# A change to a kernel

A Trainium2 kernel in raw Bass. Each change is traced through the code before it is run; then its result is given, and at the end why.

## The inputs

From the reference program:

~~~python
kernel_name = 'mk_gps_d1_gnn_r8_305a37'
~~~

The reference program's inputs, by name, type and shape:

~~~text
x: float32 [12500, 256]
src: int32 [200000]
dst: int32 [200000]
L0_gnn_weight: float32 [256, 256]
L0_gnn_attn_l: float32 [4, 64]
L0_gnn_attn_r: float32 [4, 64]
L0_mix_Wq: float32 [256, 256]
L0_mix_Wk: float32 [256, 256]
L0_mix_Wv: float32 [256, 256]
L0_mix_Wm: float32 [256, 256]
L0_mix_W1: float32 [512, 512]
L0_mix_W2: float32 [512, 256]
L0_mix_g1: float32 [256]
L0_mix_b1: float32 [256]
L0_mix_g2: float32 [256]
L0_mix_b2: float32 [256]
L0_ffn_sW1: float32 [256, 256]
L0_ffn_sb1: float32 [256]
L0_ffn_sW2: float32 [256, 128]
L0_ffn_sb2: float32 [128]
L0_ffn_sW3: float32 [128, 256]
L0_ffn_sb3: float32 [256]
L0_ffn_eW1: float32 [4, 256, 128]
L0_ffn_eb1: float32 [4, 128]
L0_ffn_eW2: float32 [4, 128, 64]
L0_ffn_eb2: float32 [4, 64]
L0_ffn_eW3: float32 [4, 64, 256]
L0_ffn_eb3: float32 [4, 256]
L0_ffn_gW: float32 [256, 4]
L0_ffn_gb: float32 [4]
~~~

## The kernel

This version passes the check below. Parts that the changes do not touch are left out, as marked.

~~~python
from contextlib import ExitStack
import concourse.bass as bass
from concourse import mybir
F32 = mybir.dt.float32
F32R = mybir.dt.float32r
I32 = mybir.dt.int32
ALU = mybir.AluOpType
ACT = mybir.ActivationFunctionType
AXX = mybir.AxisListType.X
N_NODES = 12500
C = 256
HEADS, HEAD_CH = 4, 64
MIX_HEADS, MIX_CH = 8, 32
EXPERTS, TOPK = 4, 2
LN_EPS, ATT_EPS = 1e-5, 1e-6
P = 128
R = 125
T = 4
GR = R * T
NG = N_NODES // GR
CK = C // P
BANK = 512
XT_W = C + HEADS
XA_W = XT_W + HEADS
KX_W = C + 2
W_AT, W_TOTAL = {}, 0
# ... lines 27 to 30 left out
def gps_layer(nc, A):
    ctx = ExitStack()
    with ctx:
        def sb(name, shape, dt=F32, stack=ctx):
            return stack.enter_context(nc.sbuf_tensor(name, shape, dt))
        sems = {}
        def sem(name):
            if name not in sems:
                sems[name] = ctx.enter_context(nc.semaphore("s_" + name))
            return sems[name]
        def need(eng, name, count):
            if not (isinstance(count, int) and count <= 0):
                eng.wait_ge(sem(name), count)
        table_xt = nc.dram_tensor("table_xt", [N_NODES, XT_W], F32)
        table_al = nc.dram_tensor("table_al", [N_NODES, HEADS], F32)
# ... lines 46 to 77 left out
        rs = [sb(f"rs_{n}", [R, T]) for n in "xmyzv"]
        nm = [sb(f"nm_{n}", [R, T]) for n in "xmyzv"]
        veps = [sb(f"veps_{n}", [R, T]) for n in "xmyzv"]
        nmean = [sb(f"nmean_{n}", [R, T]) for n in "xmyzv"]
        LX, LM, LY, LZ = (0, 4), 1, 2, 3
# ... lines 83 to 88 left out
        row_n = sb("row_n", [R, T, C])
# ... lines 90 to 93 left out
        w_raw = sb("w_raw", [P, W_TOTAL], stack=ctx1)
# ... lines 95 to 107 left out
        xn1 = [sb(f"xn1_{n}", [R, T, C], stack=ctx1) for n in range(2)]
# ... lines 109 to 120 left out
        row_z = sb("row_z", [R, T, C])
        base = sb("base", [R, T, C])
        xmid = [sb(f"xmid{n}", [R, T, C]) for n in range(2)]
        qf = sb("qf", [P, CK, GR])
# ... lines 125 to 143 left out
        soft = sb("soft", [R, 2, T, 4])
# ... lines 145 to 151 left out
        psum = ctx.enter_context(nc.psum_tensor("psum", [P, 8, BANK], F32))
        def colT(b, n=None):
            return psum[:, b, 0:GR] if n is None else psum[:, b:b + n, 0:GR]
        def rowt(b, j, w=C):
            return psum[0:R, b + j // 2, (j % 2) * C:(j % 2) * C + w]
        def rows4(b):
            return psum[0:R, b:b + 2, :].rearrange("p b (j n) -> p (b j) n", j=2)
        def wslice(t, name, chunk, lo=0, n=None):
            at, cols = W_AT[name]
            at += chunk * cols + lo
            return t[:, at:at + (cols if n is None else n)]
        def split_mm(pe, out, w, x, first, last):
            (wh, wl), (xh, xl) = w, x
            pe.matmul(out, wh, xh, start=first, stop=False)
            pe.matmul(out, wh, xl, start=False, stop=False)
            return pe.matmul(out, wl, xh, start=False, stop=last)
        block = ctx.enter_context(nc.Block())
        def steps(eng, step, first, last):
            turns = (last - first) // 2
            with eng.Fori(first, first + 2 * turns, 2) as i:
                step(i, first % 2)
                step(i + 1, (first + 1) % 2)
            for i in range(first + 2 * turns, last):
                step(i, i % 2)
        def dma16(v, par):
            return 16 * (v // 2 + 1) if isinstance(v, int) else 8 * (v - par) + 16
        def load_idx(sp, v, par):
            sp.dma_start(idx[par][:, 0, :], src_rows[v]).then_inc(sem(f"idx{par}"), 16)
            sp.dma_start(idx[par][:, 1, :], dst_rows[v]).then_inc(sem(f"idx{par}"), 16)
        def wr(name, chunks):
            at, cols = W_AT[name]
            return w_raw[:, at:at + chunks * cols].rearrange("p (c n) -> p c n", c=chunks)
        def rows_of(name):
            return A[name].rearrange("(c p) n -> p c n", p=P)
        def column(name):
            return A[name].rearrange("(c p) -> p c", p=P)
# ... lines 188 to 217 left out
        def enter_phase2(eng):
            for name in ("p1_pe", "p1_act", "p1_dve", "p1_pool", "tables"):
                need(eng, name, 1)
        @block.sync
        def _(sp):
            def load_x(v, par, prefix):
                sp.dma_start(xb[par][:], x_rows[v]).then_inc(sem(f"{prefix}{par}"), 16)
            load_x(0, 0, "x")
            for to, of in first_loads:
                sp.dma_start(to, of).then_inc(sem("w_first"), 16)
            load_x(1, 1, "x")
            need(sp, "xn1", 1)
            load_x(2, 0, "x")
            need(sp, "zeroed", 1)
            for to, of in later_loads:
                sp.dma_start(to, of, allow_slow_non_contiguous=True).then_inc(sem("w_later"), 16)
            def phase1(v, par):
                if not isinstance(v, int) or v + 3 < NG:
                    need(sp, "xn1", v + 2)
                    load_x(v + 3, 1 - par, "x")
                elif v + 2 <= NG:
                    need(sp, "xn1", v + 2)
                    load_x((v + 3) % 2, (v + 3) % 2, "y")
                    load_idx(sp, (v + 3) % 2, (v + 3) % 2)
                need(sp, "xts", 2 * (v + 1))
                sp.dma_start(xt_rows[v], xts[par][:, :, 0:XT_W]).then_inc(sem(f"tab{par}"), 16)
                sp.dma_start(al_rows[v], xts[par][:, :, XT_W:XA_W]).then_inc(sem(f"tab{par}"), 16)
            steps(sp, phase1, 0, NG - 5)
            for v in range(NG - 5, NG):
                phase1(v, v % 2)
            need(sp, "tab0", 32 * ((NG + 1) // 2))
            need(sp, "tab1", 32 * (NG // 2))
            sp.nop().then_inc(sem("tables"), 1)
            enter_phase2(sp)
            def phase2(i, par, a=True, c=True, more=True):
                if a and more:
                    need(sp, "gath", 128 * (i + 1))
                    load_idx(sp, i + 2, par)
                if c:
                    need(sp, "out", i - 1)
                    sp.dma_start(out_rows[i - 2], xmid[par][:]).then_inc(sem(f"st{par}"), 16)
                if a and more:
                    need(sp, "t", i + 1)
                    load_x(i + 2, par, "y")
            phase2(0, 0, c=False)
            phase2(1, 1, c=False)
            steps(sp, phase2, 2, NG - 2)
            for i in range(NG - 2, NG + 2):
                phase2(i, i % 2, a=i < NG, more=False)
            need(sp, "st0", 16 * ((NG + 1) // 2))
            need(sp, "st1", 16 * (NG // 2))
        @block.tensor
        def _(pe):
            def transposes(src, b, done):
                for c in range(CK):
                    for j in range(T):
                        last = pe.transpose(psum[:, b + c, j * R:(j + 1) * R], src[:, j, c * P:(c + 1) * P],
                                            ident[0:R, 0:R])
                last.then_inc(sem(done), 1)
            def tile(t, c, j):
                return t[:, c, j * R:(j + 1) * R]
            def p1_transpose(v, par):
                need(pe, "xn1", v + 1)
                need(pe, "x1T", v)
                transposes(xn1[par], 0, "x1t")
            def p1_k(v, par):
                need(pe, "x1T", v + 1)
                need(pe, "kf", v)
                for j in range(T):
                    for c in range(CK):
                        last = split_mm(pe, rowt(2, j), (tile(x1T_hi[par], c, j), tile(x1T_lo[par], c, j)),
                                        (wk_hi[:, c, :], wk_lo[:, c, :]), c == 0, c == CK - 1)
                last.then_inc(sem("k_mm"), 1)
            def p1_table(v, par, pair):
                need(pe, "xts", 2 * v + pair)
                for j in (2 * pair, 2 * pair + 1):
                    for c in range(CK):
                        last = split_mm(pe, psum[0:R, 4 + j % 2, 0:XA_W],
                                        (tile(x1T_hi[par], c, j), tile(x1T_lo[par], c, j)),
                                        (wx_hi[:, c, :], wx_lo[:, c, :]), c == 0, c == CK - 1)
                last.then_inc(sem("xt_mm"), 1)
            def p1_kx(v, par, pair, first=False, last=False):
                if pair == 0:
                    need(pe, "k_split", v + 1)
                    need(pe, "x_split", v + 1)
                for j in (2 * pair, 2 * pair + 1):
                    for q in range(CK):
                        end = split_mm(pe, psum[:, 6 + q, 0:KX_W],
                                       (k_hi[par][:, j, q * P:(q + 1) * P], k_lo[par][:, j, q * P:(q + 1) * P]),
                                       (xr_hi[par][:, j, :], xr_lo[par][:, j, :]),
                                       first and j == 0, last and j == T - 1)
                if pair == 1:
                    end.then_inc(sem("kx"), 1)
            def phase1(v, par, kx=True, more=True):
                p1_k(v, par)
                if more:
                    p1_transpose(v + 1, 1 - par)
                for pair in range(2):
                    p1_table(v, par, pair)
                    if kx:
                        p1_kx(v - 1, 1 - par, pair, first=isinstance(v, int) and v == 1)
            def hidden(name, chunk, o, b, x, n=CK):
                for c in range(n):
                    last = split_mm(pe, colT(b), (wslice(w_hi, name, chunk + c, o * P, P),
                                                  wslice(w_lo, name, chunk + c, o * P, P)),
                                    (x[0][:, c, :], x[1][:, c, :]), c == 0, c == n - 1)
                return last
            def p2_transpose_x(i):
                need(pe, "x_norm", i + 1)
                transposes(row_n, 2, "xt2")
            def p2_q(i):
                need(pe, "xT", i + 1)
                for q in range(CK):
                    last = hidden("Wq", 0, q, 6 + q, (xT_hi, xT_lo))
                last.then_inc(sem("q_mm"), 1)
            need(pe, "ident", 1)
            p1_transpose(0, 0)
            need(pe, "w_split1", 1)
            phase1(0, 0, kx=False)
# ... lines 337 to 365 left out
            last.then_inc(sem("p1_pe"), 1)
            def w1_part(half, o, b, x):
                for c in range(CK):
                    k = 2 * half + c
                    last = split_mm(pe, colT(b), (wslice(w_hi, "W1", k, o * P, P), wslice(w_lo, "W1", k, o * P, P)),
                                    (x[0][:, c, :], x[1][:, c, :]), k == 0, k == 3)
                return last
            def w2_pair(i, pair, c):
                if pair == 0:
                    need(pe, "h_lo", 2 * i)
                if c:
                    need(pe, *(("s1_relu", 2 * (i - 1)), ("e1_relu", 4 * (i - 2) + 1))[pair])
                for j in (2 * pair, 2 * pair + 1):
                    for k in range(4):
                        last = split_mm(pe, rowt(0, j), (tile(h_hi, k, j), tile(h_lo, k, j)),
                                        (wslice(w_hi, "W2", k), wslice(w_lo, "W2", k)), k == 0, k == 3)
                last.then_inc(sem("w2"), 1)
            def phase2(i, par, a=True, b=True, c=True, started=False):
                xT, mT, zT = (xT_hi, xT_lo), (mT_hi, mT_lo), (z_hi, z_lo)
                if b:
                    need(pe, "m_norm", i)
                    need(pe, "y", i - 1)
                    transposes(row_n, 0, "mt")
                    w1_part(0, 2, 6, xT)
                    w1_part(0, 3, 7, xT)
                    need(pe, "mT", i)
                    for o in range(2):
                        w1_part(1, o, 4 + o, mT).then_inc(sem("h_mm"), 1)
                if c:
                    need(pe, "z_norm", i - 1)
                    if not b:
                        need(pe, "y", i - 1)
                    transposes(row_z, 0, "zt")
                if b:
                    for o in range(2, 4):
                        w1_part(1, o, 4 + o, mT).then_inc(sem("h_mm"), 1)
                if a and not started:
                    need(pe, "out", i - 2)
                    p2_transpose_x(i)
                if c:
                    need(pe, "zT", i - 1)
                    if b:
                        need(pe, "h_relu", 4 * (i - 1) + 1)
                    else:
                        need(pe, "e2g", i - 2)
                    for k, x in enumerate((z_hi, z_lo)):
# ... lines 412 to 414 left out
                    if b:
                        need(pe, "h_relu", 4 * (i - 1) + 2)
                    hidden("sW1", 0, 0, 5, zT).then_inc(sem("s1_mm"), 1)
                    hidden("sW1", 0, 1, 0, zT).then_inc(sem("s1_mm"), 1)
# ... lines 419 to 466 left out
                            last = split_mm(pe, colT(2 + q), (wslice(w_hi, "eW2", e), wslice(w_lo, "eW2", e)),
                                            (e1_hi[:, e, :], e1_lo[:, e, :]), m == 0, m == 1)
                        last.then_inc(sem("e2_mm"), 1)
                    need(pe, "scaleT", i + 1)
                    need(pe, "s2_relu", i - 1)
                    for q in range(2):
                        last = pe.matmul(colT(4 + q), gate_sel[:, q, :], scaleT[:], start=True, stop=True)
                    last.then_inc(sem("gb"), 1)
                if a:
                    need(pe, "qz", i + 1)
                    for j in range(T):
                        for q in range(CK):
                            last = split_mm(pe, rowt(6, j), (tile(z_hi, q, j), tile(z_lo, q, j)),
                                            (g_hi[:, q, :], g_lo[:, q, :]), q == 0, q == CK - 1)
                        if j % 2:
                            last.then_inc(sem("m_mm"), 1)
                    if c:
                        need(pe, "e2g", i - 1)
                    elif b:
                        need(pe, "h_relu", 4 * (i - 1) + 2)
                    w1_part(0, 0, 4, xT)
                    w1_part(0, 1, 5, xT)
                if c:
                    need(pe, "s2_lo", i - 1)
                    need(pe, "e2_relu", 2 * (i - 1))
                    for j in range(T):
                        out = rowt(2, j)
                        pe.matmul(out, scaleT[:, j * R:(j + 1) * R], out_bias[:], start=True, stop=False)
                        split_mm(pe, out, (s2_hi[:, j * R:(j + 1) * R], s2_lo[:, j * R:(j + 1) * R]),
                                 (wslice(w_hi, "sW3", 0), wslice(w_lo, "sW3", 0)), False, False)
                        if j == 0:
# ... lines 498 to 504 left out
            phase2(1, 1, c=False)
            phase2(2, 0)
            steps(pe, phase2, 3, NG)
            phase2(NG, NG % 2, a=False)
            phase2(NG + 1, (NG + 1) % 2, a=False, b=False)
        @block.scalar
        def _(act):
            def normalize(out, src, which, done):
                for j in range(T):
                    last = act.activation(out[:, j, :], src(j), ACT.Identity,
                                          bias=nm[which][:, j:j + 1], scale=rs[which][:, j:j + 1])
                last.then_inc(sem(done), 1)
            def p1_norm(v, par):
                need(act, "rs_x1", v + 1)
                need(act, "x1t", v - 1)
                need(act, "x_split", v - 1)
                normalize(xn1[par], lambda j: xb[par][:, j, :], LX[par], "xn1")
            def p1_copyT(v, par):
                need(act, "x1t", v + 1)
                need(act, "xt_mm", 2 * (v - 1))
                act.activation(x1T_hi[par][:], colT(0, 2), ACT.Copy).then_inc(sem("x1T_hi"), 1)
            def phase1(v, par, more=2):
                need(act, "k_mm", v + 1)
                need(act, "k_split", v)
                act.activation(kf[:], rows4(2), ACT.Exp).then_inc(sem("k_exp"), 1)
                if more >= 1:
                    p1_copyT(v + 1, 1 - par)
                for pair in range(2):
                    need(act, "xt_mm", 2 * v + pair + 1)
                    if pair == 0:
                        need(act, f"tab{par}", 2 * dma16(v - 2, par))
                    act.activation(xts[par][:, 2 * pair:2 * pair + 2, :], psum[0:R, 4:6, 0:XA_W],
                                   ACT.Copy).then_inc(sem("xts"), 1)
                if more >= 2:
                    p1_norm(v + 2, par)
            p1_norm(0, 0)
            p1_norm(1, 1)
            p1_copyT(0, 0)
            phase1(0, 0)
            phase1(1, 1)
            steps(act, phase1, 2, NG - 3)
            need(act, "w_later", 16 * len(later_loads))
            for v in range(NG - 3, NG):
                phase1(v, v % 2, more=NG - 1 - v)
                if v == NG - 2:
                    need(act, "w2_mean", 1)
                    for k in range(4):
                        act.activation(wslice(w_hi, "W2", k), wslice(w_raw, "W2", k), ACT.Identity,
                                       bias=w2_nmean[:, k:k + 1])
                if v == NG - 1:
                    for c in range(CK):
                        act.activation(wslice(w_hi, "W1", 2 + c), wslice(w_raw, "W1", 2 + c), ACT.Identity,
                                       scale=g1_col[:, c:c + 1])
                lo, hi = plain_parts[v - (NG - 3)]
                act.activation(w_hi[:, lo:hi], w_raw[:, lo:hi], ACT.Copy).then_inc(sem("w_hi"), 1)
            def p2_norm_x(i, par):
                need(act, "rs_x", i + 1)
                normalize(row_n, lambda j: xb[par][:, j, :], LX[par], "x_norm")
            def p2_copy_xT(i):
                need(act, "xt2", i + 1)
                act.activation(xT_hi[:], colT(2, 2), ACT.Copy).then_inc(sem("xT_hi"), 1)
            p2_norm_x(0, 0)
            p2_copy_xT(0)
            need(act, "kxt_mm", 1)
            act.activation(kxT[:], psum[:, 4:6, 0:C], ACT.Copy).then_inc(sem("kxT"), 1)
            need(act, "p1_pe", 1)
            act.activation(g_hi[:], psum[:, 5, :].rearrange("p (q n) -> p q n", q=CK), ACT.Copy).then_inc(sem("g_hi"), 1)
            act.nop().then_inc(sem("p1_act"), 1)
            def relu_split(out, hi, b, bias, count, mm, done):
                need(act, mm, count)
                act.activation(out, colT(b), ACT.Relu, bias=bias)
                act.activation(hi, colT(b), ACT.Relu, bias=bias).then_inc(sem(done), 1)
            def soft_part(a, c):
                return soft[:, 0 if c else 1:2 if a else 1, :, :]
            def phase2(i, par, a=True, b=True, c=True, started=False):
                if b:
                    need(act, "mt", i)
                    act.activation(mT_hi[:], colT(0, 2), ACT.Copy).then_inc(sem("mT_hi"), 1)
                if c:
                    need(act, "rs_z", i - 1)
                    need(act, "zt", i - 2)
                    normalize(row_z, lambda j: xmid[par][:, j, :], LZ, "z_norm")
                if a and not started:
                    if b:
                        need(act, "mt", i)
                    p2_norm_x(i, par)
                if b:
                    need(act, "e2_lo", i - 2)
                for o in range(2):
                    if b:
                        relu_split(relu[0][:, o, :], h_hi[:, o, :], 4 + o, h_bias[:, o:o + 1],
                                   4 * (i - 1) + o + 1, "h_mm", "h_relu")
                    if c and o == 0:
                        need(act, "zt", i - 1)
                        act.activation(z_hi[:], colT(0, 2), ACT.Copy).then_inc(sem("z_hi"), 1)
                if b:
                    need(act, "e1_lo", 2 * (i - 2))
                    for o in range(2, 4):
                        relu_split(relu[1][:, o - 2, :], h_hi[:, o, :], 4 + o, h_bias[:, o:o + 1],
                                   4 * (i - 1) + o + 1, "h_mm", "h_relu")
                if a and not started:
                    p2_copy_xT(i)
                if c:
                    need(act, "lt", i - 1)
                    act.activation(logits[:], colT(4), ACT.Identity, bias=gate_bias[:, 0:1]).then_inc(sem("lts"), 1)
                    need(act, "s2_lo", i - 2)
                    for o in range(2):
                        relu_split(relu[2][:, o, :], s1_hi[:, o, :], 5 if o == 0 else 0, s1_bias[:, o:o + 1],
                                   2 * (i - 2) + o + 1, "s1_mm", "s1_relu")
                if a or c:
                    need(act, "soft_sub", i + 1)
                    act.activation(soft_part(a, c), soft_part(a, c), ACT.Exp).then_inc(sem("soft_exp"), 1)
                if a:
                    need(act, "q_mm", i + 1)
                    need(act, "qz", i)
                    act.activation(qf[:], colT(6, 2), ACT.Exp).then_inc(sem("q_exp"), 1)
                if c:
                    for e in range(EXPERTS):
                        if e == 0:
                            need(act, *(("h_lo", 2 * (i - 1) + 1) if b else ("e2_lo", i - 2)))
                        if e == 2:
                            need(act, *(("h_lo", 2 * (i - 1) + 2) if b else ("e1_lo", 2 * (i - 2))))
                        relu_split(relu[e // 2][:, e % 2, :], e1_hi[:, e, :], 1 + e, e1_bias[:, e:e + 1],
                                   4 * (i - 2) + e + 1, "e1_mm", "e1_relu")
                        if e == 1:
                            need(act, "gates", i - 1)
                            act.activation(top_e[:], soft[:, 0, :, :], ACT.Exp).then_inc(sem("top_exp"), 1)
                need(act, "scale_t", i + 1)
                act.activation(scaleT[:], colT(7), ACT.Copy).then_inc(sem("scaleT"), 1)
                if a:
                    need(act, "q_den", i + 1)
                    act.activation(z_hi[:], qf[:], ACT.Copy).then_inc(sem("qz_hi"), 1)
                if c:
                    need(act, "s1_lo", i - 1)
                    relu_split(relu[2][:, 0, :], s2_hi[:], 4, s2_bias[:, 0:1], i - 1, "s2_mm", "s2_relu")
                    need(act, "e1_lo", 2 * (i - 2) + 1)
                    for q in range(2):
                        need(act, "e2_mm", 2 * (i - 2) + q + 1)
                        act.activation(relu[0][:, q, :], colT(2 + q), ACT.Relu,
                                       bias=e2_bias[:, q:q + 1]).then_inc(sem("e2_relu"), 1)
                    need(act, "e2g", i - 1)
                    act.activation(h_hi[:, 0:2, :], relu[0][:], ACT.Copy).then_inc(sem("e2_hi"), 1)
                if a:
                    need(act, "rs_m", i + 1)
                    need(act, "xt2", i + 1)
                    normalize(row_n, lambda j: rowt(6, j), LM, "m_norm")
            enter_phase2(act)
            phase2(0, 0, b=False, c=False, started=True)
# ... lines 653 to 658 left out
        def _(dve):
            tt, ts, stt = dve.tensor_tensor, dve.tensor_scalar, dve.scalar_tensor_tensor
            def stats(which, tiles, src):
                for j in tiles:
                    dve.bn_stats(bn[which % 4][:, j, :], src(j))
            def aggregate(which, done):
                dve.drain()
                for j in range(T):
                    last = dve.bn_aggr(mv[which][:, j, :], bn[which % 4][:, j, :])
                last.then_inc(sem(done), 1)
            def p1_stats(v, par):
                dve.drain()
                need(dve, f"x{par}", dma16(v, par))
                need(dve, "rs_x1", v - 1)
                stats(LX[par], range(T), lambda j: xb[par][:, j, :])
                aggregate(LX[par], "mv_x1")
# ... lines 675 to 688 left out
            tt(wx_lo[:], wx_raw[:], wx_hi[:], ALU.subtract).then_inc(sem("w_split1"), 1)
            p1_stats(1, 1)
            def p1_lowT(v, par):
                need(dve, "x1T_hi", v + 1)
                tt(x1T_lo[par][:], colT(0, 2), x1T_hi[par][:], ALU.subtract).then_inc(sem("x1T"), 1)
            def phase1(v, par, more=2):
                if more >= 2:
                    p1_stats(v + 2, par)
                need(dve, "kx", v - 1)
                need(dve, "xn1", v + 1)
                if isinstance(v, int) and v < 2:
                    need(dve, "xr_ones", 1)
                dve.tensor_copy(xr_hi[par][:, :, 0:C], xn1[par][:]).then_inc(sem("xr_hi"), 1)
                need(dve, "k_exp", v + 1)
                ts(kf[:], kf[:], 1.0, None, ALU.min)
                if more >= 1:
                    p1_lowT(v + 1, 1 - par)
                dve.drain()
                stt(kf[:], rows4(2), 1.0, kf[:], ALU.add, ALU.max).then_inc(sem("kf"), 1)
                dve.drain()
                dve.tensor_copy(k_hi[par][:], kf[:]).then_inc(sem("k_hi"), 1)
# ... lines 710 to 714 left out
            def small_constants():
# ... lines 716 to 736 left out
                dve.drain()
                ts(w2_nmean[:], w2_nmean[:], -1.0 / C, None, ALU.mult).then_inc(sem("w2_mean"), 1)
                tt(gate_w[:, :, EXPERTS:2 * EXPERTS], gw_raw[:], gate_w[:, :, 0:EXPERTS], ALU.subtract)
                tt(out_bias[64:64 + EXPERTS + 1, :], ob_raw[64:64 + EXPERTS + 1, :], ob_hi[64:64 + EXPERTS + 1, :],
                   ALU.subtract)
            def second_parts(n):
                need(dve, "w_hi", n + 1)
                lo, hi = plain_parts[n]
                tt(w_lo[:, lo:hi], w_raw[:, lo:hi], w_hi[:, lo:hi], ALU.subtract).then_inc(sem("w_lo"), 1)
                if n == 1:
                    for k in range(4):
                        stt(wslice(w_lo, "W2", k), wslice(w_raw, "W2", k), w2_nmean[:, k:k + 1],
                            wslice(w_hi, "W2", k), ALU.add, ALU.subtract)
                if n == 2:
                    for c in range(CK):
                        stt(wslice(w_lo, "W1", 2 + c), wslice(w_raw, "W1", 2 + c), g1_col[:, c:c + 1],
                            wslice(w_hi, "W1", 2 + c), ALU.mult, ALU.subtract)
            def x_stats(v, par):
                need(dve, f"y{par}", dma16(v, par))
                need(dve, "rs_x", v - 1)
                stats(LX[par], range(T), lambda j: xb[par][:, j, :])
                aggregate(LX[par], "mv_x")
            def p2_lowT(i):
                need(dve, "xT_hi", i + 1)
                tt(xT_lo[:], colT(2, 2), xT_hi[:], ALU.subtract).then_inc(sem("xT"), 1)
            for v in range(NG - 3, NG):
                if v == NG - 1:
# ... lines 764 to 777 left out
            for q in range(CK):
                ts(ksum_h[:, q, q * per:(q + 1) * per], head_mask[:, 0:P:MIX_CH], kx[:, q, C:C + 1], None, ALU.mult)
            need(dve, "kv_mm", 1)
            for q in range(CK):
                last = tt(kvT[:, q, :], psum[:, 1, q * P:(q + 1) * P], head_mask[:], ALU.mult)
            last.then_inc(sem("kvT"), 1)
            second_parts(2)
            need(dve, "g_hi", 1)
            tt(g_lo[:], psum[:, 5, :].rearrange("p (q n) -> p q n", q=CK), g_hi[:],
               ALU.subtract).then_inc(sem("g_split"), 1)
            dve.nop().then_inc(sem("p1_dve"), 1)
            def soft_chain_in(i, par, a, c):
                lt = psum[0:R, 4, :].rearrange("p (j n) -> p j n", j=T)
                if c:
                    need(dve, "ltt", i - 1)
                    dve.tensor_copy(soft[:, 0, :, :], lt[:, :, EXPERTS:2 * EXPERTS])
                if a:
                    need(dve, "gath", 128 * (i + 1))
                    tt(soft[:, 1, :, :], ag[par][:], xg[par][:, :, C:C + HEADS], ALU.add)
                dve.drain()
                if c:
                    tt(soft[:, 0, :, :], lt[:, :, 0:EXPERTS], soft[:, 0, :, :], ALU.add).then_inc(sem("l_read"), 1)
                if a:
                    stt(soft[:, 1, :, :], soft[:, 1, :, :], 0.01, soft[:, 1, :, :], ALU.mult, ALU.max)
                s, m = soft_views(a, c)
                dve.drain()
                dve.reduce_max(m, s, AXX)
                dve.drain()
                tt(s, s, m.unsqueeze(3).broadcast_to(s.shape), ALU.subtract).then_inc(sem("soft_sub"), 1)
            def soft_views(a, c):
                lo, hi = (0 if c else 1), (2 if a else 1)
                return soft[:, lo:hi, :, :], soft_s[:, lo:hi, :]
            def soft_chain_out(i, a, c):
                s, m = soft_views(a, c)
                need(dve, "soft_exp", i + 1)
                dve.reduce_sum(m, s, AXX)
                dve.drain()
                dve.reciprocal(m, m)
                dve.drain()
                last = tt(s, s, m.unsqueeze(3).broadcast_to(s.shape), ALU.mult)
                if c:
                    last.then_inc(sem("gates"), 1)
                dve.drain()
            def compare(i):
                g = soft[:, 0, :, :]
                for n, op in enumerate((ALU.is_ge, ALU.is_gt)):
                    tt(cmpb[:, :, :, n, :], g.unsqueeze(2).broadcast_to([R, T, EXPERTS, EXPERTS]),
                       g.unsqueeze(3).broadcast_to([R, T, EXPERTS, EXPERTS]), op)
                dve.drain()
                cm = cmpb[:].rearrange("p t e n j -> p t (e n j)")
                tt(cm, cm, beats[:].rearrange("p e n j -> p (e n j)").unsqueeze(1).broadcast_to(
                    [R, T, 2 * EXPERTS * EXPERTS]), ALU.mult)
                dve.drain()
                dve.reduce_sum(rank[:], cmpb[:].rearrange("p t e n j -> p t e (n j)"), AXX)
# ... lines 832 to 848 left out
            def one_over_den(i):
                need(dve, "den", i + 1)
                ts(rden[:], psum[0:R, 6, 0:T * MIX_HEADS].rearrange("p (j h) -> p j h", j=T), ATT_EPS, None, ALU.add)
                dve.drain()
                dve.reciprocal(rden[:], rden[:])
                dve.drain()
                dve.tensor_copy(rden_hi[:], rden[:])
                dve.drain()
                dve.tensor_copy(scale_rows[:, :, 8:8 + MIX_HEADS], rden_hi[:])
                tt(scale_rows[:, :, 40:40 + MIX_HEADS], rden[:], rden_hi[:], ALU.subtract).then_inc(sem("den_rows"), 1)
            def graph_layer(v, par):
                dve.drain()
                need(dve, "base", v)
                for h in range(HEADS):
                    for j in range(T):
                        part = xg[par][:, j, h * HEAD_CH:(h + 1) * HEAD_CH]
                        al = soft[:, 1, j, h:h + 1]
                        if h == 0:
                            last = ts(gnn[:, j, :], part, al, nm[LX[par]][:, j:j + 1], ALU.mult, ALU.add)
                        else:
                            last = stt(gnn[:, j, :], part, al, gnn[:, j, :], ALU.mult, ALU.add)
                    if h == HEADS - 1:
                        last.then_inc(sem("gnn"), 1)
                    dve.drain()
            def phase2(i, par, a=True, b=True, c=True, more=True, started=False):
                if b:
                    need(dve, "mT_hi", i)
                    tt(mT_lo[:], colT(0, 2), mT_hi[:], ALU.subtract).then_inc(sem("mT"), 1)
                if b:
                    graph_layer(i - 1, 1 - par)
                if c:
                    need(dve, "z_hi", i - 1)
                    tt(z_lo[:], colT(0, 2), z_hi[:], ALU.subtract).then_inc(sem("zT"), 1)
                if a and not started:
                    p2_lowT(i)
                if a or c:
                    soft_chain_in(i, par, a, c)
                    soft_chain_out(i, a, c)
                if c:
                    compare(i)
                if a:
                    need(dve, "q_exp", i + 1)
                    ts(qf[:], qf[:], 1.0, None, ALU.min)
                    dve.drain()
                    stt(qf[:], colT(6, 2), 1.0, qf[:], ALU.add, ALU.max).then_inc(sem("q"), 1)
                if c:
                    top_weights(i)
                if a:
                    one_over_den(i)
                if a and more:
                    x_stats(i + 1, 1 - par)
                if b:
                    need(dve, "w2", 2 * i - 1)
                    need(dve, "rs_y", i - 1)
                    stats(LY, (0, 1), lambda j: rowt(0, j))
                if a:
                    need(dve, "dx", i + 1)
                    tt(qf[:], qf[:], colT(6, 2), ALU.mult).then_inc(sem("q_den"), 1)
                if b:
                    need(dve, "w2", 2 * i)
                    stats(LY, (2, 3), lambda j: rowt(0, j))
                    aggregate(LY, "mv_y")
                if a:
                    need(dve, "qz_hi", i + 1)
                    tt(z_lo[:], qf[:], z_hi[:], ALU.subtract).then_inc(sem("qz"), 1)
                if c:
                    need(dve, "e2_relu", 2 * (i - 1))
                    need(dve, "gb", i - 1)
                    tt(relu[0][:], relu[0][:], colT(4, 2), ALU.mult).then_inc(sem("e2g"), 1)
                if b:
                    need(dve, "rs_y", i)
                    need(dve, f"st{1 - par}", dma16(i - 3, 1 - par))
                    for j in range(T):
                        last = stt(xmid[1 - par][:, j, :], rowt(0, j), rs[LY][:, j:j + 1], g2_bc[:],
                                   ALU.mult, ALU.mult)
                    last.then_inc(sem("y"), 1)
# ... lines 925 to 959 left out
        def _(pool):
            ptt, pts = pool.tensor_tensor, pool.tensor_scalar
            def rstd(which, mvs, count, done, plus_one=None):
                need(pool, mvs, count)
                ptt(veps[which][:], mv[which][:, :, 1], eps[:], ALU.add)
                pts(nmean[which][:], mv[which][:, :, 0], -1.0, None, ALU.mult)
                pool.drain()
                ptt(rs[which][:], veps[which][:], neg_half[:], ALU.pow)
                pool.drain()
                if plus_one is not None:
                    pts(plus_one[:], rs[which][:], 1.0, None, ALU.add)
                ptt(nm[which][:], nmean[which][:], rs[which][:], ALU.mult).then_inc(sem(done), 1)
            pool.memset(ident[:], 0.0)
            pool.memset(neg_half[:], -0.5)
# ... lines 974 to 979 left out
            pool.memset(gate_bias[:], 0.0)
            pool.memset(gate_w[:].bitcast(F32), 0.0)
            pool.memset(out_bias[:].bitcast(F32), 0.0).then_inc(sem("zeroed"), 1)
            for n in range(2):
                pool.memset(xr_hi[n][:, :, C:C + 1].bitcast(F32), 1.0)
                pool.memset(xr_hi[n][:, :, C + 1:C + 2].bitcast(F32), 0.0)
                last = pool.memset(xr_lo[n][:, :, C:C + 2].bitcast(F32), 0.0)
            last.then_inc(sem("xr_ones"), 1)
            def p1_rstd(v, par):
                need(pool, "xn1", v - 1)
                rstd(LX[par], "mv_x1", v + 1, "rs_x1")
            def phase1(v, par, more=True):
                if more:
                    p1_rstd(v + 2, par)
                need(pool, "xr_hi", v + 1)
                need(pool, "kx", v - 1)
                ptt(xr_lo[par][:, :, 0:C], xn1[par][:], xr_hi[par][:, :, 0:C], ALU.subtract).then_inc(sem("x_split"), 1)
                need(pool, "k_hi", v + 1)
                ptt(k_lo[par][:], kf[:], k_hi[par][:], ALU.subtract).then_inc(sem("k_split"), 1)
# ... lines 999 to 1009 left out
            phase1(1, 1)
            steps(pool, phase1, 2, NG - 3)
            def rs_of_x(v, par):
                need(pool, f"idx{par}", 2 * dma16(v, par))
                need(pool, "t", v - 1)
                need(pool, "gnn", v - 1)
                rstd(LX[par], "mv_x", v + 1, "rs_x", plus_one=rs1[par])
            for v in range(NG - 3, NG):
                if v == NG - 1:
                    need(pool, "xn1", NG)
                    rs_of_x(0, 0)
                phase1(v, v % 2, more=v + 2 < NG)
            pool.nop().then_inc(sem("p1_pool"), 1)
            def gathers(par):
                for j in range(T):
                    pool.indirect_dma_start(xg[par][:, j, :], None, table_xt.ap(), bass.IndirectOffsetOnAxis(
                        idx[par][:, 1, j:j + 1], 0)).then_inc(sem("gath"), 16)
                    pool.indirect_dma_start(ag[par][:, j, :], None, table_al.ap(), bass.IndirectOffsetOnAxis(
                        idx[par][:, 0, j:j + 1], 0)).then_inc(sem("gath"), 16)
            def low(out, src, hi, done):
                ptt(out, src, hi, ALU.subtract).then_inc(sem(done), 1)
            def phase2(i, par, a=True, b=True, c=True, more=True):
                if a:
                    gathers(par)
                if b:
                    for n in range(2):
                        need(pool, "h_relu", 4 * (i - 1) + 2 * n + 2)
                        low(h_lo[:, 2 * n:2 * n + 2, :], relu[n][:], h_hi[:, 2 * n:2 * n + 2, :], "h_lo")
                if c:
                    need(pool, "s1_relu", 2 * (i - 1))
                    low(s1_lo[:], relu[2][:], s1_hi[:], "s1_lo")
                if b:
                    need(pool, "t", i)
                    need(pool, "gnn", i)
                    bv = base[:].rearrange("p j (h d) -> p j h d", h=HEADS)
                    ptt(bv, bv, gnn[:].unsqueeze(2).broadcast_to([R, T, HEADS, HEAD_CH]),
                        ALU.add).then_inc(sem("base"), 1)
                if c:
                    for n in range(2):
                        need(pool, "e1_relu", 4 * (i - 2) + 2 * n + 2)
                        low(e1_lo[:, 2 * n:2 * n + 2, :], relu[n][:], e1_hi[:, 2 * n:2 * n + 2, :], "e1_lo")
                if a and more:
                    rs_of_x(i + 1, 1 - par)
                if b:
                    need(pool, "y", i - 1)
                    rstd(LY, "mv_y", i, "rs_y")
                if c:
                    need(pool, "s2_relu", i - 1)
                    low(s2_lo[:], relu[2][:, 0, :], s2_hi[:], "s2_lo")
                if a:
                    need(pool, "m_norm", i)
                    rstd(LM, "mv_m", i + 1, "rs_m")
                if b:
                    need(pool, "z_norm", i - 1)
                    rstd(LZ, "mv_z", i, "rs_z")
            enter_phase2(pool)
            phase2(0, 0, b=False, c=False)
            phase2(1, 1, c=False)
            phase2(2, 0)
            steps(pool, phase2, 3, NG - 1)
            phase2(NG - 1, (NG - 1) % 2, more=False)
            phase2(NG, NG % 2, a=False)
            phase2(NG + 1, (NG + 1) % 2, a=False, b=False)
_INS = ["x", "src", "dst", "L0_gnn_weight", "L0_gnn_attn_l", "L0_gnn_attn_r", "L0_mix_Wq", "L0_mix_Wk", "L0_mix_Wv",
# ... lines 1074 to 1076 left out
def kernel(**inputs):
# ... lines 1078 to 1082 left out
    for name in _INS:
        a = np.ascontiguousarray(inputs[name])
        arrays[f"in_{name}"] = a
        aps[name] = nc.dram_tensor(f"in_{name}", a.shape, mybir.dt.from_np(a.dtype), kind="ExternalInput").ap()
    aps["out"] = nc.dram_tensor("out_0", (N_NODES, C), F32, kind="ExternalOutput").ap()
# ... lines 1088 to 1091 left out
~~~

## The check

Each version is built for the chip and then run in the instruction-level simulator with its race detector on. The run must end, and the outputs must be finite and agree with the reference within bounds. A version can fail by a data race, a semaphore race, a deadlock, NaN or inf, wrong values, a read of memory that it has not written, or a refusal by the build. The simulator fills memory that was never written with NaN and refuses most reads of bytes that still belong to an earlier tile. The race detector takes semaphore waits and drains, with what follows from them, as order. Queue order serves between TensorE's matmuls and transposes, except in the row-tile case below; on another engine it does not order a compute instruction's write after an earlier compute instruction's read, whatever the distance. It also counts as data races, when nothing orders them, two engines on one PSUM bank and 32-partition quadrant, reads included; two matmuls from different row tiles of one tiling mode into one bank and quadrant; and two Pool instructions in which different Q7 cores both read or both write the same 16 partitions, the cores being counted from each operand's start partition. A wait on an engine's compute instruction covers its earlier compute instructions. Most reads of SBUF or PSUM bytes last written under another tensor's name are refused, padding included.

## Change 1, to the kernel above

~~~diff
--- before.py
+++ after.py
@@ -226,17 +226,17 @@
             for to, of in first_loads:
                 sp.dma_start(to, of).then_inc(sem("w_first"), 16)
             load_x(1, 1, "x")
-            need(sp, "xn1", 1)
+            need(sp, "xn1", T)
             load_x(2, 0, "x")
             need(sp, "zeroed", 1)
             for to, of in later_loads:
                 sp.dma_start(to, of, allow_slow_non_contiguous=True).then_inc(sem("w_later"), 16)
             def phase1(v, par):
                 if not isinstance(v, int) or v + 3 < NG:
-                    need(sp, "xn1", v + 2)
+                    need(sp, "xn1", T * (v + 2))
                     load_x(v + 3, 1 - par, "x")
                 elif v + 2 <= NG:
-                    need(sp, "xn1", v + 2)
+                    need(sp, "xn1", T * (v + 2))
                     load_x((v + 3) % 2, (v + 3) % 2, "y")
                     load_idx(sp, (v + 3) % 2, (v + 3) % 2)
                 need(sp, "xts", 2 * (v + 1))
@@ -268,18 +268,19 @@
             need(sp, "st1", 16 * (NG // 2))
         @block.tensor
         def _(pe):
-            def transposes(src, b, done):
-                for c in range(CK):
-                    for j in range(T):
+            def transposes(src, b, done, norm=None, before=0):
+                for j in range(T):
+                    if norm is not None:
+                        need(pe, norm, before + j + 1)
+                    for c in range(CK):
                         last = pe.transpose(psum[:, b + c, j * R:(j + 1) * R], src[:, j, c * P:(c + 1) * P],
                                             ident[0:R, 0:R])
                 last.then_inc(sem(done), 1)
             def tile(t, c, j):
                 return t[:, c, j * R:(j + 1) * R]
             def p1_transpose(v, par):
-                need(pe, "xn1", v + 1)
                 need(pe, "x1T", v)
-                transposes(xn1[par], 0, "x1t")
+                transposes(xn1[par], 0, "x1t", "xn1", T * v)
             def p1_k(v, par):
                 need(pe, "x1T", v + 1)
                 need(pe, "kf", v)
@@ -323,8 +324,7 @@
                                     (x[0][:, c, :], x[1][:, c, :]), c == 0, c == n - 1)
                 return last
             def p2_transpose_x(i):
-                need(pe, "x_norm", i + 1)
-                transposes(row_n, 2, "xt2")
+                transposes(row_n, 2, "xt2", "x_norm", T * i)
             def p2_q(i):
                 need(pe, "xT", i + 1)
                 for q in range(CK):
@@ -382,20 +382,21 @@
                 last.then_inc(sem("w2"), 1)
             def phase2(i, par, a=True, b=True, c=True, started=False):
                 xT, mT, zT = (xT_hi, xT_lo), (mT_hi, mT_lo), (z_hi, z_lo)
-                if b:
-                    need(pe, "m_norm", i)
+                def hidden_of_xn():
+                    w1_part(0, 0, 4, xT)
+                    w1_part(0, 1, 5, xT)
+                if b:
                     need(pe, "y", i - 1)
-                    transposes(row_n, 0, "mt")
+                    transposes(row_n, 0, "mt", "m_norm", T * (i - 1))
                     w1_part(0, 2, 6, xT)
                     w1_part(0, 3, 7, xT)
                     need(pe, "mT", i)
                     for o in range(2):
                         w1_part(1, o, 4 + o, mT).then_inc(sem("h_mm"), 1)
                 if c:
-                    need(pe, "z_norm", i - 1)
                     if not b:
                         need(pe, "y", i - 1)
-                    transposes(row_z, 0, "zt")
+                    transposes(row_z, 0, "zt", "z_norm", T * (i - 2))
                 if b:
                     for o in range(2, 4):
                         w1_part(1, o, 4 + o, mT).then_inc(sem("h_mm"), 1)
@@ -473,6 +474,10 @@
                         last = pe.matmul(colT(4 + q), gate_sel[:, q, :], scaleT[:], start=True, stop=True)
                     last.then_inc(sem("gb"), 1)
                 if a:
+                    if not c:
+                        if b:
+                            need(pe, "h_relu", 4 * (i - 1) + 2)
+                        hidden_of_xn()
                     need(pe, "qz", i + 1)
                     for j in range(T):
                         for q in range(CK):
@@ -482,10 +487,7 @@
                             last.then_inc(sem("m_mm"), 1)
                     if c:
                         need(pe, "e2g", i - 1)
-                    elif b:
-                        need(pe, "h_relu", 4 * (i - 1) + 2)
-                    w1_part(0, 0, 4, xT)
-                    w1_part(0, 1, 5, xT)
+                        hidden_of_xn()
                 if c:
                     need(pe, "s2_lo", i - 1)
                     need(pe, "e2_relu", 2 * (i - 1))
@@ -511,9 +513,8 @@
         def _(act):
             def normalize(out, src, which, done):
                 for j in range(T):
-                    last = act.activation(out[:, j, :], src(j), ACT.Identity,
-                                          bias=nm[which][:, j:j + 1], scale=rs[which][:, j:j + 1])
-                last.then_inc(sem(done), 1)
+                    act.activation(out[:, j, :], src(j), ACT.Identity, bias=nm[which][:, j:j + 1],
+                                   scale=rs[which][:, j:j + 1]).then_inc(sem(done), 1)
             def p1_norm(v, par):
                 need(act, "rs_x1", v + 1)
                 need(act, "x1t", v - 1)
@@ -538,8 +539,8 @@
                 if more >= 2:
                     p1_norm(v + 2, par)
             p1_norm(0, 0)
+            p1_copyT(0, 0)
             p1_norm(1, 1)
-            p1_copyT(0, 0)
             phase1(0, 0)
             phase1(1, 1)
             steps(act, phase1, 2, NG - 3)
@@ -574,8 +575,10 @@
                 need(act, mm, count)
                 act.activation(out, colT(b), ACT.Relu, bias=bias)
                 act.activation(hi, colT(b), ACT.Relu, bias=bias).then_inc(sem(done), 1)
-            def soft_part(a, c):
-                return soft[:, 0 if c else 1:2 if a else 1, :, :]
+            def soft_exp(i, a, c):
+                need(act, "soft_sub", i + 1)
+                part = soft[:, 0 if c else 1:2 if a else 1, :, :]
+                act.activation(part, part, ACT.Exp).then_inc(sem("soft_exp"), 1)
             def phase2(i, par, a=True, b=True, c=True, started=False):
                 if b:
                     need(act, "mt", i)
@@ -611,9 +614,8 @@
                     for o in range(2):
                         relu_split(relu[2][:, o, :], s1_hi[:, o, :], 5 if o == 0 else 0, s1_bias[:, o:o + 1],
                                    2 * (i - 2) + o + 1, "s1_mm", "s1_relu")
-                if a or c:
-                    need(act, "soft_sub", i + 1)
-                    act.activation(soft_part(a, c), soft_part(a, c), ACT.Exp).then_inc(sem("soft_exp"), 1)
+                if c:
+                    soft_exp(i, a, c)
                 if a:
                     need(act, "q_mm", i + 1)
                     need(act, "qz", i)
@@ -634,6 +636,8 @@
                 if a:
                     need(act, "q_den", i + 1)
                     act.activation(z_hi[:], qf[:], ACT.Copy).then_inc(sem("qz_hi"), 1)
+                if a and not c:
+                    soft_exp(i, a, c)
                 if c:
                     need(act, "s1_lo", i - 1)
                     relu_split(relu[2][:, 0, :], s2_hi[:], 4, s2_bias[:, 0:1], i - 1, "s2_mm", "s2_relu")
@@ -695,7 +699,7 @@
                 if more >= 2:
                     p1_stats(v + 2, par)
                 need(dve, "kx", v - 1)
-                need(dve, "xn1", v + 1)
+                need(dve, "xn1", T * (v + 1))
                 if isinstance(v, int) and v < 2:
                     need(dve, "xr_ones", 1)
                 dve.tensor_copy(xr_hi[par][:, :, 0:C], xn1[par][:]).then_inc(sem("xr_hi"), 1)
@@ -881,10 +885,9 @@
                     tt(z_lo[:], colT(0, 2), z_hi[:], ALU.subtract).then_inc(sem("zT"), 1)
                 if a and not started:
                     p2_lowT(i)
-                if a or c:
+                if c:
                     soft_chain_in(i, par, a, c)
                     soft_chain_out(i, a, c)
-                if c:
                     compare(i)
                 if a:
                     need(dve, "q_exp", i + 1)
@@ -904,6 +907,10 @@
                 if a:
                     need(dve, "dx", i + 1)
                     tt(qf[:], qf[:], colT(6, 2), ALU.mult).then_inc(sem("q_den"), 1)
+                if a and not c:
+                    dve.drain()
+                    soft_chain_in(i, par, a, c)
+                    soft_chain_out(i, a, c)
                 if b:
                     need(dve, "w2", 2 * i)
                     stats(LY, (2, 3), lambda j: rowt(0, j))
@@ -986,7 +993,7 @@
                 last = pool.memset(xr_lo[n][:, :, C:C + 2].bitcast(F32), 0.0)
             last.then_inc(sem("xr_ones"), 1)
             def p1_rstd(v, par):
-                need(pool, "xn1", v - 1)
+                need(pool, "xn1", T * (v - 1))
                 rstd(LX[par], "mv_x1", v + 1, "rs_x1")
             def phase1(v, par, more=True):
                 if more:
@@ -1016,7 +1023,7 @@
                 rstd(LX[par], "mv_x", v + 1, "rs_x", plus_one=rs1[par])
             for v in range(NG - 3, NG):
                 if v == NG - 1:
-                    need(pool, "xn1", NG)
+                    need(pool, "xn1", T * NG)
                     rs_of_x(0, 0)
                 phase1(v, v % 2, more=v + 2 < NG)
             pool.nop().then_inc(sem("p1_pool"), 1)
@@ -1057,10 +1064,10 @@
                     need(pool, "s2_relu", i - 1)
                     low(s2_lo[:], relu[2][:, 0, :], s2_hi[:], "s2_lo")
                 if a:
-                    need(pool, "m_norm", i)
+                    need(pool, "m_norm", T * i)
                     rstd(LM, "mv_m", i + 1, "rs_m")
                 if b:
-                    need(pool, "z_norm", i - 1)
+                    need(pool, "z_norm", T * (i - 1))
                     rstd(LZ, "mv_z", i, "rs_z")
             enter_phase2(pool)
             phase2(0, 0, b=False, c=False)
~~~

### Trace

1. Hunks in order.
- Sync: waits on `xn1` become `T`, `T * (v + 2)` (T=4); they guard reloads of `xb`.
- PE `transposes`: j becomes the outer loop, with an optional wait `before + j + 1` per j; PSUM banks b, b+1.
- `p1_transpose`, `p2_transpose_x`, "mt" and "zt": bases `T*v`, `T*i`, `T*(i-1)`, `T*(i-2)` on `xn1`, `x_norm`, `m_norm`, `z_norm`.
- PE phase2: `hidden_of_xn` (banks 4, 5) moves ahead of the `qz` wait when c is false.
- ACT `normalize`: one increment per j.
- ACT start: `p1_copyT(0, 0)` goes before `p1_norm(1, 1)`.
- ACT `soft_exp`: for a without c it moves after `qz_hi`.
- DVE: `xn1` scaled; for a without c the softmax chain moves after `q_den`, behind a drain.
- Pool: `xn1` (twice), `m_norm`, `z_norm` scaled.

2. Counts. `normalize` now does `.then_inc(sem(done), 1)` four times a call, on one engine. After `p1_norm(v)`, `xn1` is 4(v+1).
- PE v=0 waits 1..4; v=12 waits 49..52; v=24 waits 97..100, and NG=25 calls give 100.
- DVE v=0 waits 4. Pool `T*(v-1)` is nonpositive for v=0 and 1, so `need` skips it; at v=24 it is 92.
- Sync before `load_x(2, 0)` waits 4, all of tile 0; then `phase1(0)` waits 8 before `load_x(3, 1)`, all of tile 1. The last index waits 100 in the `v + 2 <= NG` branch at v=23.
- Pool waits `T * NG` = 100 before `rs_of_x(0, 0)`.

Each keeps its old meaning of whole tiles done.

3. Phase 2 counts. `x_norm` after ACT step i is 4(i+1); PE waits 4i+1..4i+4. `m_norm` is 4(i+1) after step i; PE at step i waits 4(i-1)+1..4i. Pool's `T * i` before `rstd(LM, ...)` is the end of the previous normalize. `z_norm` starts at i=2: after step i it is 4(i-1); PE waits 4(i-2)+1..4(i-1), so 1..4 at i=2 and 97..100 at i=NG+1=26. Pool at i waits 4(i-1) before overwriting `rs[LZ]`; at i=25 that is 96, given by ACT step 25. All four names are scaled on every printed wait. Only one engine adds to each name, so no foreign increment can meet a wait.

4. Does an early transpose read a slice not yet written? `src[:, j, ...]` is read after `need(pe, norm, before + j + 1)`, and ACT's j-th activation wrote `out[:, j, :]` and carried that increment. The Trainium skill (PSUM) says that engine-attached updates fire on instruction completion, so slice j has landed. The other direction: `xn1[par]` is rewritten only after `need(act, "x1t", v - 1)`, and `row_n` after "mt" or "xt2". Those are set by the last transpose, j=3, c=1. The Trainium skill (TensorE) gives program-order completion for matmuls, so all eight are covered.

5. Do the earlier starts break a PSUM bank? The "mt" transposes write banks 0, 1 while ACT still reads `rowt(6, j)`, banks 6, 7: different banks. Next, `w1_part(0, 2, 6, xT)` writes bank 6; it follows the wait on 4i for j=3, so every ACT read of 6 and 7 is finished. Earlier readers of 0, 1: DVE's `y` is waited for ahead of the transposes, and the first `m_norm` increment comes behind all older ACT instructions. For "zt", with b true, `need(pe, "mT", i)` covers the DVE read, which itself followed `mT_hi`. With b false the `y` wait still stands ahead. For "xt2", banks 2, 3, `need(pe, "out", i - 2)` is untouched. The swap of the j and c loops changes no address, and transposes into disjoint columns accumulate nothing. No collision arises here.

6. ACT start order. `p1_copyT(0, 0)` waits `x1t` 1 and skips `xt_mm` -2. PE gives `x1t` after "ident" and `xn1` 4, both independent of `p1_norm(1, 1)`. `p1_norm(1, 1)` needs `rs_x1` 2, from Pool after DVE's `p1_stats(1, 1)`, which skips `rs_x1` 0 and needs only `x1` data, loaded before Sync's `xn1` wait. The `p1_lowT(0, ...)` call is in an unprinted part; it needs only `x1T_hi` 1. No cycle.

7. `hidden_of_xn` at i=0: what was lost with `need(pe, "qz", 1)` ahead of banks 4, 5? Their last phase 1 readers are ACT's `kxT` and `g_hi` and DVE's `g_lo`. ACT's `p1_act` and DVE's `p1_dve` follow those reads, and `enter_phase2` waits for both names. Independently, the denominator and `dx` matmuls that stand before this point consume `qf` and `scaleT`, produced by DVE and ACT phase 2 instructions queued after those reads. W1's `w_lo` is written in `second_parts` before `p1_dve` as well. `xT_lo` is waited for in `p2_q` (`need(pe, "xT", i + 1)`).

8. At i=1: `need(pe, "h_relu", 4 * (i - 1) + 2)` = 2 covers ACT's reads of banks 4, 5 (o=0, 1) and moved along with the call. The new position puts only the `rowt(6, j)` matmuls (banks 6, 7) between the first half in 4, 5 and later code, so `start=True` there clears no bits of 4 or 5. With c false, `gb` and the logits do not touch bank 4. ACT's h relu for o=0, 1 comes early in step 1 and does not wait on this PE point. For c true the call stays after `e2g`.

9. Softmax move, i=0. DVE: `q` → `one_over_den` → `x_stats(1, 1)` → `q_den` → `soft_chain_in` → waits `soft_exp` 1. ACT: `q_exp` → `scaleT` → `q_den` → `qz_hi` → waits `soft_sub` 1 → `soft_exp`. ACT needs `q_den`, already issued by DVE; DVE needs `soft_exp`, for which ACT needs only `soft_sub`. No loop. `gath` 128 comes from `gathers(0)`, the first thing Pool does in phase 2. Pool's `rs_of_x(1, 1)` needs `mv_x` 2, issued before the chain.

10. i=1. DVE waits `w2` 1, `dx` 2, then the chain with `gath` 256, then `w2` 2. Pool's `gathers(1)` opens its step 1 and is behind step 0, whose `rs_m` needs `mv_m`, after `qz` and the step 0 chain: satisfied by then. PE's w2 needs `h_lo`, after those gathers and `h_relu` only. From i=2, c is true and both engines keep the old place, and `soft_exp` counts i+1 continue at 3. ACT and DVE use the same `a and not c` condition.

11. Data order of the moved chain. `graph_layer(0)` at i=1 reads `soft[:, 1]` computed at i=0 and ends in a drain; the chain then overwrites it behind a further `dve.drain()`. `ag[0]` is refilled by `gathers` at i=2, after Pool waited `gnn` 1, a DVE instruction later than the i=0 chain; `ag[1]` at i=3 follows `gnn` 2 likewise.

12. Which drains left the old place? Before `ts(qf...)` none is needed: `q_exp` orders it, and ACT had waited `qz`. `rden` and `bn` rewrites still follow the drain between `ts` and `stt` on `qf`. `z_lo` reads `qf` after `qz_hi`, which followed `q_den`. Nothing is exposed.

13. The remaining operands are unchanged views on the same engines; waits such as `T * i` are linear like the existing `4 * (i - 1) + 1`. Unprinted parts of `phase2`, `small_constants`, `top_weights` and `kernel` are not judged.

14. Weighing: every printed wait on a rescaled counter is consistent, and the moved blocks form no cycle. The riskiest new access is the earlier write of banks 4, 5 in `hidden_of_xn`; at i=1 it is closed by `need(pe, "h_relu", 4 * (i - 1) + 2)`, and at i=0 by the DVE and ACT results consumed earlier. The forecast is a pass, with the residual risk in unprinted waits.

Verdict before the run: it passes the check (chance of passing: 87 in 100).

### Result

The version failed with a data race.

~~~text
RaceCondition: Single-core race (core 0)
WRITE(qf) without proper synchronization with prior op READ(w_raw) which is DVE instruction #381, but this WRITE is only synchronized with DVE instructions through #380.
Prior Instruction I-3344 : DVE TensorTensor wait:S[s_w_hi]>=3 out=[dt.float32r@w_lo_set+4864:[[6656, 128], [1, 1792]]] in=[dt.float32@w_raw_set+4864:[[6656, 128], [1, 1792]], dt.float32r@w_hi_set+4864:[[6656, 128], [1, 1792]]] op=AluOpType.subtract  update:S[s_w_lo]++1
Current Instruction I-2616 : ACT Activation wait:S[s_q_mm]>=1 out=[dt.float32@qf_set:[[1000, 128], [1, 1000]]] in=[dt.float32@psum_set+3072:[[4096, 128], [512, 2], [1, 500]], 0, 1, 0] func=ActivationFunctionType.Exp  update:S[s_q_exp]++1
~~~

## Trying a fix

ACT's first `q_exp`, waiting for `q_mm` 1, writes `qf` over bytes that `w_raw` occupied. DVE #381 is the `w_lo` subtraction of `second_parts(2)`, behind `w_hi` 3. #380, the last one covered, is likely the final `kvT` product, reached through `p1_pe`. `enter_phase2(act)` also waits for `p1_dve`, but `dve.nop()` carries that increment, and a nop does not report completion of the engine work before it unless a wait or drain that covers that work stands ahead of it; none does here. In the old order ACT waited for `soft_sub` 1, a DVE phase 2 result, before `q_exp`; moving `soft_exp` behind `qz_hi` removed it. A real DVE completion after `second_parts(2)` is required. `g_split` is set once, by the `g_lo` subtraction after it. Adding it to `enter_phase2` covers every caller's dependence on that nop; the last ACT and Pool results before their nops, `g_hi` and `k_split`, already feed this chain.

~~~diff
--- before.py
+++ after.py
@@ -217,5 +217,5 @@
                        (W_AT["eW1"][0] + 2 * 128, W_TOTAL)]
         def enter_phase2(eng):
-            for name in ("p1_pe", "p1_act", "p1_dve", "p1_pool", "tables"):
+            for name in ("p1_pe", "p1_act", "p1_dve", "g_split", "p1_pool", "tables"):
                 need(eng, name, 1)
         @block.sync
~~~

`g_split` 1 completes after every DVE read in `second_parts(2)`, so ACT's wait orders `qf` behind them. Its increment precedes the already awaited `p1_dve` in DVE order, and its producer needs only `g_hi` 1 from before ACT's entry, so no new cycle appears. No tensor or count changes. The remaining risk is another ordering lost with the moved softmax chain, hidden by this first report, especially in unprinted lines. Chance of passing: 84 in 100.

The patched version passed the check.

The run confirms that the added `g_split` wait removes the reported race; the patched version was not run on a chip. It cures the fault. Every caller of `enter_phase2` now waits for `g_lo`, giving up any overlap before it. A wait on `g_split` only before the first `q_exp` would also order the reported pair; that version was not run. "Its increment precedes the already awaited `p1_dve`": only the instruction does; the nop may signal first. That `k_split` "already feed[s] this chain" rests on left-out PE lines.

## Why change 1 failed

The deciding rule is on the Trainium skill's PSUM page: a semaphore increment on a trailing nop is not a completion signal. Before the change, ACT's `need(act, "soft_sub", i + 1)` stood ahead of the first write of `qf`, and the DVE instruction behind it came after the drains in `soft_chain_in`. The hazard is real on a chip by the nop rule; whether the timing corrupts `w_lo` is not run.

The trace in hindsight. Step 7 went wrong with "ACT's `p1_act` and DVE's `p1_dve` follow those reads, and `enter_phase2` waits for both names". It took issue order before a nop for completion, though both increments are printed on `nop()`. Its remark that `w_lo` is written "before `p1_dve` as well" leans on the same assumption.

Step 12 listed which drains left the old place on DVE, not the wait that left ACT's. "Before `ts(qf...)` none is needed" looked only at `qf` under its own name, not at the bytes below it; its reason that ACT "had waited `qz`" does not hold at step 0, where `need` skips the count 0. "Nothing is exposed" was false. Step 14 repeated the miss: it called the write of banks 4, 5 the riskiest new access.

Step 9 even wrote ACT's new order with `q_exp` first, but tested it only for a cycle. Asking what lay under `qf` would have led to `w_raw` with `stack=ctx1`, read late by `second_parts(2)`. The closing of `ctx1` is not printed, but the message shows the overlap, since it sets the write of `qf` against a read of `w_raw`. The patched version gives that handshake `g_split`, which sits on a real DVE result.

To carry over. When a change moves a cross-engine wait later, check every instruction it used to precede, including first writes to reused memory. Do not let an increment on a nop stand in for completion of the engine work before it, unless a wait or drain that covers that work stands ahead of the nop.
